# A change to a kernel

A Trainium2 kernel in raw Bass. Each change is traced through the code before it is run; then its result is given, and at the end why.

## The inputs

From the reference program:

~~~python
kernel_name = 'mk_early_fusion_d1_tok_img768_r4_aaea8b'
~~~

The reference program's inputs, by name, type and shape:

~~~text
x: float32 [8, 3, 96, 96]
txt: float32 [8, 128, 192]
L0_tok_proj_w: float32 [192, 768]
L0_tok_proj_b: float32 [192]
L0_tok_pos_embed: float32 [1, 36, 192]
L0_attn_e: float32 [2, 512, 192]
L0_attn_p: float32 [2, 512, 192]
L0_attn_ln_w: float32 [192]
L0_attn_W_qk: float32 [12, 192]
L0_attn_W_o: float32 [192, 2304]
L0_attn_wte: float32 [50257, 192]
L0_ffn_ln_w: float32 [192]
L0_ffn_w_router: float32 [192, 16]
L0_ffn_wi: float32 [16, 192, 768]
L0_ffn_wo: float32 [16, 768, 192]
~~~

## The kernel

This version passes the check below. Parts that the changes do not touch are left out, as marked.

~~~python
import numpy as np
import concourse.bass as bass
from concourse import mybir
from contextlib import ExitStack
NBATCH, SEQ, EMB, HEADS = 8, 164, 192, 12
IMG = 36
EF = 2 * IMG
SA = 128
SB = SEQ - SA
EC = 96
E0, E1 = 128, EMB - 128
HB = 3
# ... lines 13 to 16 left out
SLOTS = NBATCH + NBT
# ... lines 18 to 21 left out
NSLOT = 4
VOCAB = 50257
WR = 14
# ... lines 25 to 47 left out
GROUPS = [(0, 8), (8, 9), (9, 10), (10, 11)]
STAGE = [(0, 9), (9, SLOTS)]
def program(nc, patches, projw, projb, pos, txtA, txtB, txtBp, wqk, lnw, lnc, wte, wo_attn,
# ... lines 51 to 57 left out
    with ctx:
# ... lines 59 to 62 left out
        def sem(name):
            return ctx.enter_context(nc.semaphore(name))
# ... lines 65 to 70 left out
        H = sb("H", [128, SLOTS, EMB])
        hB = sb("hB", [SB, NBATCH, EMB])
# ... lines 73 to 76 left out
        wr_sb = sb("wr_sb", [EC, 2, EXP])
        rstd = sb("rstd", [128, 2, NBATCH])
        nmr = sb("nmr", [128, 2, NBATCH])
# ... lines 80 to 82 left out
        zT = sb("zT", [EC, 2, SEQ])
        w2 = sb("w2", [EC, 2, HEADS])
        Awf = sb("AwA", [128, 2 * HEADS * SA])
        AwA, AwB = Awf[0:EC, :].rearrange("p (k h s) -> p k h s", k=2, h=HEADS), sb("AwB", [EC, 2, HEADS, SB])
        PA, PB = sb("PA", [128, HEADS, SA]), sb("PB", [HB * SB, NG, SEQ])
        PTA = [sb(f"PTA{x}", [128, HEADS, SA], f32r) for x in "HL"]
        PTB0, PTB1 = ([sb(f"PTB{i}{x}", [128, HEADS, SB], f32r) for x in "HL"] for i in range(2))
        negmax, lsum, rn = sb("negmax", [128, 16]), sb("lsum", [128, 16]), sb("rn", [128, 16])
        rinv = sb("rinv", [128, 16])
        oTA, oTB = sb("oTA", [128, WCH, SA]), sb("oTB", [128, WCH, NBATCH * SB])
        wbuf = sb("wbuf", [128, WBUF * WR * EMB])
        wchunk = [wbuf[:, i * WR * EMB:(i + 1) * WR * EMB] for i in range(WBUF)]
        WIN, WON = 2 * FC * 128, FC * EMB
        wx = [sb(f"wx{q}", [128, WIN + WON]) for q in range(NSLOT)]
        wi_sb = [w[0:EC, 0:WIN].rearrange("p (k c m) -> p k c m", k=2, c=FC) for w in wx]
        wo_x = [w[:, WIN:WIN + WON].rearrange("p (c e) -> p c e", c=FC) for w in wx]
        wtail = sb("wtail", [WTAIL, EMB])
        plain = wx[0][:, :]
        psums = wx[1][:, 0:WPLAIN * EMB]
# ... lines 102 to 111 stand in the diff
        nT = wbuf[0:EC, 0:2 * SLOTS * 128].rearrange("p (k n) -> p k n", k=2)
        pay = sb("pay", [128, SLOTS, DW])
        payf = pay[:, :, :].rearrange("p j w -> p (j w)")
        mat32 = payf[:, 0:NMAT * 128]
        norm, base = pay[:, :, D_X:D_X + EMB], pay[:, :, D_BASE:D_BASE + EMB]
        drow = H[:, :, :]
        xb = [Awf[0:T, q * DW:(q + 1) * DW] for q in range(XBUF)]
        ysb = [paf[0:T, p * EMB:(p + 1) * EMB] for p in range(2)]
        yrow = [sb(f"yrow{p}", [T, 1], i32) for p in range(2)]
        xT = paf[0:EC, 2 * EMB:2 * EMB + 2 * T].rearrange("p (k n) -> p k n", k=2)
        hT = Awf[:, XBUF * DW:XBUF * DW + FC * T].rearrange("p (c n) -> p c n", c=FC)
        fst = sb("fst", [128, SLOTS, 6])
        fmv = sb("fmv", [128, SLOTS, 2])
        var = sb("var", [128, 2, SLOTS])
        rsq, nwt = sb("rsq", [128, 2, SLOTS]), sb("nwt", [128, 2, SLOTS])
# ... lines 127 to 142 left out
        ln96, one = sb("ln96", [EC, 2]), sb("one", [128, 1])
# ... lines 144 to 146 left out
        bS = [pb("bS0"), pb("bS1")]
        bT = [pb("bT0"), pb("bT1")]
        bO = [pb("bO0"), pb("bO1")]
        bE = pb("bE")
        bJ = pb("bJ")
        cst_in, cst2_in, mat_in, pat_in, txt_in, hb_in, pos_in, w_in, late_in, wo_in = (sem(n) for n in
            ("cst_in", "cst2_in", "mat_in", "pat_in", "txt_in", "hb_in", "pos_in", "w_in", "late_in", "wo_in"))
        wte_in = [sem(f"wte_in{i}") for i in range(WBUF)]
        wte_first = sem("wte_first")
        plain_in, plain_used = sem("plain_in"), sem("plain_used")
# ... lines 157 to 163 stand in the diff
        t_ready, t_used = sem("t_ready"), sem("t_used")
        o_ready, o_used, e_ready, e_used = (sem(n) for n in ("o_ready", "o_used", "e_ready", "e_used"))
        j_ready, j_used, jb_ready = sem("j_ready"), sem("j_used"), sem("jb_ready")
        acc_ready, avg_sum, avg_ready, c_ready, c_used = (sem(n) for n in ("acc_ready", "avg_sum", "avg_ready", "c_ready", "c_used"))
        tl_used, vl_ready, vz_ready = (sem(n) for n in ("tl_used", "vl_ready", "vz_ready"))
        rinv_ready, w2_ready = sem("rinv_ready"), sem("w2_ready")
        var_ready, pow_ready, basepar_ready, base_ready = (sem(n) for n in ("var_ready", "pow_ready", "basepar_ready", "base_ready"))
        norm_ready, nT_sum, nT_ready, lg_ready, le_ready, lx_ready = (sem(n) for n in
            ("norm_ready", "nT_sum", "nT_ready", "lg_ready", "le_ready", "lx_ready"))
        oh_ready, rank_ready, kp_ready, grank_ready, pos_ready, tab_ready = (sem(n) for n in
            ("oh_ready", "rank_ready", "kp_ready", "grank_ready", "pos_ready", "tab_ready"))
        jb_used, hc_ready = sem("jb_used"), sem("hc_ready")
        be_ready, be_row = sem("be_ready"), sem("be_row")
        ohz_ready, zero_ready, zero_done, scattered = sem("ohz_ready"), sem("zero_ready"), sem("zero_done"), sem("scattered")
        wi_in, wox_in = ([sem(f"{n}{p}") for p in range(NSLOT)] for n in ("wi_in", "wox_in"))
        x_in = [sem(f"x_in{q}") for q in range(XBUF)]
        xT_sum, xT_ready = sem("xT_sum"), sem("xT_ready")
        h0_sum, h1_sum, h0_ready, h1_ready, y_sum, y_ready = (sem(n) for n in
            ("h0_sum", "h1_sum", "h0_ready", "h1_ready", "y_sum", "y_ready"))
        y_out = [sem(f"y_out{p}") for p in range(2)]
        drop_ready, drop_out, pool_seq, ones_ready = (sem(n) for n in ("drop_ready", "drop_out", "pool_seq", "ones_ready"))
        even_stored, odd_stored = sem("even_stored"), sem("odd_stored")
        def is0(b):
            return isinstance(b, int) and b == 0
# ... lines 188 to 204 left out
        def pt_round(q, x, bank):
            if q < 3:
                return PTA[x][:, 4 * q:4 * q + 4, :], bank[:, 0:4 * SA].rearrange("p (h s) -> p h s", h=4)
            if q == 3:
                return PTB0[x][:, :, :], bank[:, 0:HEADS * SB].rearrange("p (h s) -> p h s", h=HEADS)
            return PTB1[x][0:SB, :, :], bank[0:SB, 0:HEADS * SB].rearrange("p (h s) -> p h s", h=HEADS)
        def o_round(b, g):
            if g < 3:
                return oTA[:, 4 * g:4 * g + 4, :], bO[g % 2][:, 0:4 * SA].rearrange("p (h s) -> p h s", h=4)
            return oTB[:, 0:HEADS, ds(b * SB, SB)], bO[1][:, 0:HEADS * SB].rearrange("p (h s) -> p h s", h=HEADS)
        def e_round(b, g):
            if g < 3:
                return oTA[:, HEADS + 2 * g:HEADS + 2 * g + 2, :], bE[:, 0:2 * SA].rearrange("p (h s) -> p h s", h=2)
            return oTB[:, HEADS:WCH, ds(b * SB, SB)], bE[:, 0:6 * SB].rearrange("p (h s) -> p h s", h=6)
# ... lines 219 to 223 left out
        BANK = (1, 0, 0, 1, 0)
# ... lines 225 to 229 left out
        def _(sp):
            def plain_loads(sp):
                for n in range(WPLAIN):
                    if n:
                        sp.wait_ge(plain_used, 4 * n)
# ... lines 235 to 245 stand in the diff
            sp.dma_start(H[0:BP, NBATCH:SLOTS, :], txtBp).then_inc(late_in, 16)
            sp.dma_start(cst2[:], cst2_d[:, 0:C_MAT]).then_inc(cst2_in, 16)
            sp.dma_start(wtail[:], wte[VOCAB - WTAIL:VOCAB, :]).then_inc(wtail_in, 16)
            sp.dma_start(mat32, cst2_d[:, C_MAT:NCST2]).then_inc(mat_in, 16)
            plain_loads(sp)
            for w in wte_in:
                sp.wait_ge(w, 16 * ((WCHUNKS - WPLAIN) // WBUF - 1))
            sp.wait_ge(zero_ready, 1)
            for n in range(XROWS // (ZB * T)):
                sp.dma_start(xd[n * ZB * T:(n + 1) * ZB * T, :].rearrange("(p n) e -> p n e", n=ZB),
                             zeros[0:T, :].unsqueeze(1).to_broadcast([T, ZB, DW])).then_inc(zero_done, 16)
            def weights(e, q):
                sp.dma_start(wi_sb[q], wi[ds(e, 1)].rearrange("x p k c m -> (x p) k c m")).then_inc(wi_in[q], 16)
                sp.dma_start(wo_x[q], wo[ds(e, 1)].rearrange("x p c e -> (x p) c e")).then_inc(wox_in[q], 16)
            for q in range(2, NSLOT):
                weights(q, q)
            sp.wait_ge(acc_ready, 1)
            for q in range(2):
                weights(q, q)
            sp.wait_ge(scattered, 16 * SLOTS)
            for q in range(XBUF - 1):
                rows(sp, q, q)
            nb = count_blocks(sp)
            def block_loads(i, q, extra):
                b = i * XBUF + q
                if extra:
                    with sp.If(b + NSLOT < nb):
                        e = sp.value_load(beI[0:1, ds(b + NSLOT - EXP, 1)], min_val=0, max_val=EXP - 1)
                        sp.wait_ge(y_sum, b + 1)
                        weights(e, q)
                else:
                    sp.wait_ge(y_sum, b + 1)
# ... lines 278 to 285 left out
            with sp.If(EXP < nb):
                block_loads(EXP // XBUF - 1, XBUF - 1, True)
                with sp.Fori(EXP // XBUF, (MAXB + XBUF - 1) // XBUF) as i:
                    for q in range(XBUF):
                        with sp.If(i * XBUF + q + 1 < nb):
                            block_loads(i, q, True)
            sp.wait_ge(y_out[0], (nb + 1) // 2 * 16)
            sp.sem_inc(even_stored, 1)
            sp.wait_ge(y_out[1], nb // 2 * 16)
            sp.sem_inc(odd_stored, 1)
            sp.wait_ge(drop_out, 16 * SLOTS)
        @block.gpsimd
        def _(pool):
# ... lines 299 to 310 left out
            pool.wait_ge(pool_step, 2)
            nc.gpsimd.memset(zeros[:, D_ROW:D_ROW + 1], float(BIG)).then_inc(zero_ready, 1)
            def rsqrt(y, x, k):
# ... lines 314 to 320 stand in the diff
                    hs, ss, dst = (slice(4 * g, 4 * g + 4), slice(0, SA), AwA) if g < 3 else (slice(0, HEADS), slice(SA, SEQ), AwB)
                    for k in ks:
                        o = dst[:, k, hs, :]
                        nc.gpsimd.tensor_tensor(o, zT[:, k, ss].unsqueeze(1).to_broadcast(list(o.shape)),
                                                w2[:, k, hs].unsqueeze(2).to_broadcast(list(o.shape)),
                                                ALU.mult).then_inc(aw_ready, 1)
            def add_wte(c, s, before):
                if is0(before):
# ... lines 329 to 332 left out
                pool.dma_start(wchunk[s], wv[:, ds(c, 1), :].rearrange("p c x -> p (c x)"), accum_op=ALU.add,
                               max_dma_last_dim=WR * EMB * 4 // 2).then_inc(wte_in[s], 16)
            def add_wte_nth(i, r):
                add_wte(6 * i + r + WBUF, r % 2, 3 * i + r // 2)
            def normalise(b, rounds=range(SPR)):
                for r in rounds:
                    pool.wait_ge(rn_ready, SPR * b + r + 1)
                    if r < 3:
                        t, q = PA[:, 4 * r:4 * r + 4, :], rn[:, 4 * r:4 * r + 4]
                    else:
                        q0 = 2 * (r - 3)
# ... lines 344 to 357 stand in the diff
                    if r is not None and k < 3:
                        add_wte_nth(i, r + k)
                    if k == 0:
                        weigh(b + 1, t_before(b, "z") + 1, (0, 1), (0, 1))
                    elif k == 1:
                        weigh(b + 1, t_before(b, "z") + 1, (0, 1), (2,))
# ... lines 364 to 366 left out
                    elif k == 2:
                        normalise(b + 1, (1,))
                        weigh(b + 1, t_before(b, "z") + 1, (0, 1), (3,))
# ... lines 370 to 373 left out
            def add_mean():
                pool.wait_ge(c_used, 1)
                pool.wait_ge(j_used, NBATCH - 2)
                nc.gpsimd.tensor_tensor(H[:, 0:NBATCH, :], H[:, 0:NBATCH, :], cN[:, :].unsqueeze(1).to_broadcast([128, NBATCH, EMB]),
# ... lines 378 to 384 stand in the diff
            iteration(NBATCH - 2, 0, None)
            normalise(LAST, range(3, SPR))
            for g in range(1, len(GROUPS)):
# ... lines 388 to 397 left out
            for B, (k0, k1) in enumerate(STAGE):
                pool.wait_ge(pos_ready, B + 1)
                pool.wait_ge(base_ready, k1)
                for j in range(k0, k1):
# ... lines 402 to 409 left out
                pool.sem_inc(pool_seq, 1)
                to_out(ysb[q % 2], yrow[q % 2][:, 0:1], y_out[q % 2])
            for_blocks(pool, nb, block_step)
# ... lines 413 to 419 stand in the diff
                act.dma_start(dst, src).then_inc(w_in, 16)
            for dst, src in ((lncol[:], lnc), (flnb[:], flnw), (wr_sb[:], wrt)):
                act.dma_start(dst, src).then_inc(late_in, 16)
            act.wait_ge(cst_in, 16)
# ... lines 424 to 435 stand in the diff
                                     ACT.Copy).then_inc(t_used, 1)
            def values(b):
                act.wait_ge(z_ready, 2 * (b + 1))
                if not is0(b):
                    act.wait_ge(e_ready, 4 * b)
                for v, z, n in ((vA, zA, 128), (vB, zB, SB)):
                    nc.scalar.activation(v[0][0:n, 0:E0], z[0:n, 0:E0], ACT.Copy)
                    nc.scalar.activation(v[0][0:n, E0 + E1:E0 + 2 * E1], z[0:n, E0:EMB], ACT.Copy).then_inc(v_ready, 1)
            def exps(b, rounds):
                for r in rounds:
                    act.wait_ge(max_ready, SPR * b + r + 1)
                    bank = bS[r % 2]
                    if r < 3:
                        for j in range(4):
                            h = 4 * r + j
                            last = nc.scalar.activation(PA[:, h, :], bank[:, j * SA:(j + 1) * SA], ACT.Exp,
                                                        bias=negmax[:, h:h + 1], accum_out=lsum[:, h:h + 1])
                    else:
                        for j in range(2):
                            q = 2 * (r - 3) + j
                            last = nc.scalar.activation(PB[:, q, :], bank[0:HB * SB, j * SEQ:(j + 1) * SEQ], ACT.Exp,
                                                        bias=negmax[0:HB * SB, 12 + q:13 + q],
                                                        accum_out=lsum[0:HB * SB, 12 + q:13 + q])
                    last.then_inc(exp_ready, 1)
            def t_copy(b, q):
                act.wait_ge(t_ready, t_before(b, q) + 1)
                dst, src = pt_round(q, 0, bT[BANK[q]])
                nc.scalar.activation(dst, src, ACT.Copy).then_inc(t_used, 1)
            def o_copy(b, g):
                act.wait_ge(o_ready, 4 * b + g + 1)
                dst, src = o_round(b, g)
                nc.scalar.activation(dst, src, ACT.Copy, scale=lncol[:, 0:1]).then_inc(o_used, 1)
# ... lines 468 to 488 left out
            act.wait_ge(w2_ready, 1)
            act.wait_ge(t_used, 1)
            for h in range(HEADS):
# ... lines 492 to 497 stand in the diff
            act.wait_ge(late_in, 16 * 4)
            iteration(0)
            iteration(1)
            act.wait_ge(mat_in, 16)
            nc.scalar.activation(mat[:, :, :].rearrange("p m s -> p (m s)"), mat32, ACT.Copy).then_inc(mat_ready, 1)
            with act.Fori(2, LAST) as b:
                iteration(b)
            def bases(g):
                act.wait_ge(basepar_ready, g + 1)
                for k in range(*GROUPS[g]):
                    nc.scalar.activation(base[:, k, :], H[:, ORD[k], :], ACT.Identity, bias=nmb[:, k:k + 1],
                                         scale=rsq1[:, k:k + 1]).then_inc(base_ready, 1)
            def nt_copy(done, k, j0, bank):
                act.wait_ge(nT_sum, done)
                nc.scalar.activation(nT[:, k, j0 * 128:(j0 + 4) * 128], bank[0:EC, 0:512], ACT.Copy).then_inc(nT_ready, 1)
            def nt_slot(done, j, bank):
                act.wait_ge(nT_sum, done)
                nc.scalar.activation(nT[:, :, j * 128:(j + 1) * 128], bank[0:EC, 0:256].rearrange("p (k n) -> p k n", k=2),
                                     ACT.Copy).then_inc(nT_ready, 1)
            def lx_exp(B):
                k0, k1 = STAGE[B]
                act.wait_ge(le_ready, B + 1)
                nc.scalar.activation(lx[:, k0:k1, :], lg[:, k0:k1, :], ACT.Exp).then_inc(lx_ready, 1)
# ... lines 521 to 544 left out
            def hidden(b):
                act.wait_ge(h0_sum, b + 1)
                nc.scalar.activation(hT[:, 0:4, :], bO[0][:, 0:4 * T].rearrange("p (c n) -> p c n", c=4), ACT.Relu).then_inc(h0_ready, 1)
# ... lines 548 to 572 left out
        def _(dve):
            chain = [0]
            def link(ins):
                chain[0] += 1
                ins.then_inc(dve_step, 1)
                dve.wait_ge(dve_step, chain[0])
            def newton(x, y, t):
                link(nc.vector.tensor_tensor(t, y, y, ALU.mult))
                link(nc.vector.tensor_tensor(t, t, x, ALU.mult))
                link(nc.vector.tensor_scalar(t, t, -0.5, 1.5, ALU.mult, ALU.add))
                link(nc.vector.tensor_tensor(y, y, t, ALU.mult))
            nc.vector.memset(ones[:], 1.0).then_inc(ones_ready, 1)
            nc.vector.memset(one[:], 1.0)
            nc.vector.memset(oneX[:], 1.0)
            nc.vector.memset(H[BP:128, NBATCH:SLOTS, :], 0.0).then_inc(ohz_ready, 1)
            link(nc.vector.memset(mv[:, :, :, :].rearrange("p a b c -> p (a b c)"), 1.0))
# ... lines 589 to 611 stand in the diff
                link(last)
                for b in range(b0, b1):
                    last = nc.vector.bn_aggr(mv[:, 0, b, :], st6[:, 0, b, :])
                link(last)
                nc.vector.tensor_scalar(nmr[:, :, b0:b1], mv[:, :, b0:b1, 1], 1.0 + eps, eps * eps, ALU.mult, ALU.add).then_inc(var_ready, 1)
            def factors(b0, b1, k):
                x, y, t = nmr[:, :, b0:b1], rstd[:, :, b0:b1], nwz[:, :, b0:b1]
                dve.wait_ge(pow_ready, k)
# ... lines 620 to 629 stand in the diff
                nc.vector.tensor_scalar(zB[0:SB, :], hB[:, ds(b, 1), :].rearrange("p b e -> p (b e)"), rstd[0:SB, 1, ds(b, 1)],
                                        nmr[0:SB, 1, ds(b, 1)], ALU.mult, ALU.add).then_inc(z_ready, 1)
            def row_max(b, r):
                dve.wait_ge(score_ready, SPR * b + r + 1)
                if r < 3:
                    nc.vector.tensor_reduce(negmax[:, 4 * r:4 * r + 4], bS[r % 2][:, :].rearrange("p (h s) -> p h s", h=4),
                                            X, ALU.max, negate=True).then_inc(max_ready, 1)
                else:
                    q = 12 + 2 * (r - 3)
                    nc.vector.tensor_reduce(negmax[0:HB * SB, q:q + 2], bS[r % 2][0:HB * SB, 0:2 * SEQ].rearrange("p (h s) -> p h s", h=2),
                                            X, ALU.max, negate=True).then_inc(max_ready, 1)
            def row_factor(b, r):
                dve.wait_ge(exp_ready, SPR * b + r + 1)
                n, q0, q1, c = (128, 4 * r, 4 * r + 4, C_NA) if r < 3 else (HB * SB, 6 + 2 * r, 8 + 2 * r, C_NB)
# ... lines 644 to 646 left out
            def t_low(b, q):
                dve.wait_ge(t_used, t_before(b, q) + 1)
                dst, src = pt_round(q, 1, bT[BANK[q]])
                nc.vector.tensor_tensor(dst, src, pt_round(q, 0, bT[0])[0], ALU.subtract).then_inc(tl_used, 1)
# ... lines 651 to 654 left out
            def value_low(b):
                dve.wait_ge(v_ready, 2 * (b + 1))
                for v, z, n in ((vA, zA, 128), (vB, zB, SB)):
# ... lines 658 to 661 left out
            def plain_sum(b, k):
                dve.wait_ge(plain_in, 16 * (b + 1))
                q = slice(k * EMB // 4, (k + 1) * EMB // 4)
                nc.vector.tensor_reduce(psums.rearrange("p (n e) -> p n e", e=EMB)[:, ds(b, 1), q].rearrange("p n e -> p (n e)"),
                                        plain.rearrange("p (r e) -> p e r", e=EMB)[:, q, :], X, ALU.add).then_inc(plain_used, 1)
            def wo_sum(i):
                c = ds(i * WSC, WSC)
                nc.vector.tensor_reduce(ws[:, 0, c], wo_sb[:, 0:HEADS, c].rearrange("p h e -> p e h"), X, ALU.add)
                nc.vector.tensor_reduce(ws[:, 1, c], wo_sb[:, HEADS:WCH, c].rearrange("p h e -> p e h"), X, ALU.add).then_inc(ws_ready, 1)
            def plain_total():
                dve.wait_ge(plain_used, 4 * WPLAIN)
                dve.wait_ge(wtail_in, 16)
                link(nc.vector.tensor_reduce(wsum[:, :], psums.rearrange("p (n e) -> p e n", e=EMB), X, ALU.add))
                link(nc.vector.tensor_tensor(wsum[0:WTAIL, :], wsum[0:WTAIL, :], wtail[:, :], ALU.add))
            def slot_total(s):
                dve.wait_ge(wte_in[s], 16 * ((WCHUNKS - WPLAIN) // WBUF - 1))
                for k in range(2):
                    q = slice(k * EMB // 2, (k + 1) * EMB // 2)
                    last = nc.vector.tensor_reduce(wfold[:, q], wchunk[s].rearrange("p (r e) -> p e r", e=EMB)[:, q, :], X, ALU.add)
                link(last)
                last = nc.vector.tensor_tensor(wsum[:, :], wsum[:, :], wfold[:, :], ALU.add)
# ... lines 683 to 686 left out
            def residual_b(i):
                dve.wait_ge(jb_ready, i + 1)
                j = NBATCH + i
                nc.vector.tensor_tensor(H[0:BP, j, :], JBANK[i][0:BP, 0:EMB], H[0:BP, j, :], ALU.add).then_inc(jb_used, 1)
                dve.wait_ge(jb_used, i + 1)
            def residual(b):
                dve.wait_ge(j_ready, b + 1)
                row = H[:, ds(b, 1), :].rearrange("p b e -> p (b e)")
# ... lines 695 to 703 stand in the diff
                                    w2[:, 0, :].unsqueeze(2).to_broadcast([EC, HEADS, SB]), ALU.mult).then_inc(awB0_ready, 1)
# ... lines 705 to 716 stand in the diff
                row_max(b, 4)
                row_factor(b, 3)
                row_factor(b, 4)
            def iteration(b):
                t_low(b, 0)
                t_low(b, 1)
                b_rows(b)
                e_copy(b, 0)
                t_low(b, 2)
                e_copy(b, 1)
# ... lines 727 to 732 stand in the diff
                t_low(b, 4)
                row_max(b + 1, 1)
                plain_sum(b, 2)
# ... lines 736 to 743 left out
                if not is0(b):
# ... lines 745 to 750 left out
            def mean():
                dve.wait_ge(avg_sum, 1)
                nc.vector.tensor_scalar(avg[:, :], bJ[:, 0:2], 1.0 / VOCAB, None, ALU.mult).then_inc(avg_ready, 1)
            def mean_rows():
                dve.wait_ge(c_ready, 1)
                link(nc.vector.tensor_copy(cS[:, :], bJ[:, 0:EMB]))
                nc.vector.tensor_scalar(cN[:, :], bJ[:, 0:EMB], cst[:, C_NA:C_NA + 1], -1.0, ALU.mult, ALU.mult).then_inc(c_used, 1)
                for i in range(NBT):
                    last = nc.vector.scalar_tensor_tensor(H[:, NBATCH + i, :], cS[:, :], cst[:, C_NBP + i:C_NBP + i + 1],
                                                          H[:, NBATCH + i, :], ALU.mult, ALU.add)
                link(last)
            def row_stats(k0, k1):
                for k in range(k0, k1):
                    last = nc.vector.bn_stats(fst[:, k, :], H[:, ORD[k], :])
                link(last)
            def variance(g):
                k0, k1 = GROUPS[g]
                for k in range(k0, k1):
                    last = nc.vector.bn_aggr(fmv[:, k, :], fst[:, k, :])
                link(last)
                v = fmv[:, k0:k1, 1]
                link(nc.vector.tensor_scalar(var[:, 0, k0:k1], v, 1e-5, None, ALU.add))
# ... lines 773 to 779 stand in the diff
                    last = nc.vector.tensor_scalar(norm[:, k, :], H[:, ORD[k], :], fmv[:, k, 0:1], rsq[:, 1, k:k + 1],
                                                   ALU.subtract, ALU.mult)
                link(last)
            def weighted(g):
                k0, k1 = GROUPS[g]
                nc.vector.tensor_tensor(norm[:, k0:k1, :], norm[:, k0:k1, :],
                                        flnb[:, :].unsqueeze(1).to_broadcast([128, k1 - k0, EMB]), ALU.mult).then_inc(norm_ready, 1)
                link(nc.vector.tensor_scalar(rsq1[:, k0:k1], rsq[:, 0, k0:k1], 1.0, None, ALU.add))
                nc.vector.scalar_tensor_tensor(nmb[:, k0:k1], fmv[:, k0:k1, 0], -1.0, rsq[:, 0, k0:k1], ALU.mult,
# ... lines 789 to 795 left out
            def routed(B):
                (k0, k1), s = STAGE[B], STAGE[B][1] - STAGE[B][0]
                bc = [128, s, EXP]
                dve.wait_ge(lg_ready, B + 1)
                logits = bS[1][:, k0 * EXP:k1 * EXP].rearrange("p (j x) -> p j x", j=s)
                em = cst2[:, C_EM:C_EM + EXP].unsqueeze(1).to_broadcast(bc)
                l, t = part(lg, B), part(l1, B)
                link(nc.vector.tensor_reduce(part(lmax, B), logits, X, ALU.max))
                nc.vector.tensor_tensor(l, logits, part(lmax, B).unsqueeze(2).to_broadcast(bc), ALU.subtract).then_inc(le_ready, 1)
# ... lines 805 to 809 left out
                nc.vector.tensor_tensor(part(oh, B), em, part(lidx, B).unsqueeze(2).to_broadcast(bc), ALU.is_equal).then_inc(oh_ready, 1)
# ... lines 811 to 822 left out
            def place(B):
# ... lines 824 to 837 left out
                if B:
                    link(nc.vector.tensor_tensor(bex[:, :], cum[:, :, :].rearrange("p t x -> p (t x)"),
                                                 cst2[:, C_BI:C_BI + 1].to_broadcast([128, 2 * EXP]), ALU.is_le))
                    nc.vector.tensor_reduce(beC[:, :], bex[:, :], X, ALU.add).then_inc(be_ready, 1)
# ... lines 842 to 856 left out
                nc.vector.tensor_tensor(part(posI, B), part(drop, B), part(posF, B), ALU.add).then_inc(pos_ready, 1)
# ... lines 858 to 936 left out
            nc.vector.tensor_scalar(nbI[:, 0:1], cum[0:1, 1, EXP - 1:EXP], 1.0 / T, EXP + 0.25, ALU.mult, ALU.add).then_inc(tab_ready, 1)
            dve.wait_ge(base_ready, SLOTS)
            for j in range(SLOTS):
                n = 128 if ORD[j] < NBATCH else BP
                nc.vector.scalar_tensor_tensor(drow[0:n, ORD[j], :], norm[0:n, j, :], pay[0:n, j, D_RP:D_RP + 1], base[0:n, j, :], ALU.mult, ALU.add)
            link(nc.vector.scalar_tensor_tensor(dropF[:, :], kept[:, :], float(BIG), pay[:, :, D_ROW], ALU.mult, ALU.add))
            nc.vector.tensor_copy(dropI[:, :], dropF[:, :]).then_inc(drop_ready, 1)
            def xt_copy(b):
                dve.wait_ge(xT_sum, b + 1)
                nc.vector.tensor_copy(xT, bT[1][0:EC, 0:2 * T].rearrange("p (k n) -> p k n", k=2)).then_inc(xT_ready, 1)
            nb = count_blocks(dve)
            xt_copy(0)
            def block_step(i, q):
                b, p = i * XBUF + q, q % 2
                dve.wait_ge(h1_sum, b + 1)
                nc.vector.tensor_scalar(hT[:, 4:6, :], bO[1][:, 0:2 * T].rearrange("p (c n) -> p c n", c=2), 0.0, None,
                                        ALU.max).then_inc(h1_ready, 1)
                xt_copy(b + 1)
                if q >= 2 or not is0(i):
# ... lines 956 to 958 left out
                nc.vector.scalar_tensor_tensor(ysb[p], bE[0:T, 0:EMB], xb[q][:, D_RP:D_RP + 1], xb[q][:, D_BASE:D_BASE + EMB],
                                               ALU.mult, ALU.add).then_inc(y_ready, 1)
            for_blocks(dve, nb, block_step)
        @block.tensor
        def _(pe):
            SPLIT = ((0, 0), (1, 0), (0, 1))
            def mm(o, l, r, start=True, stop=True):
                return nc.tensor.matmul(o, l, r, start=start, stop=stop, skip_group_check=True)
            def stay_warm(bank, n):
# ... lines 968 to 995 stand in the diff
            def z_transpose(b, par):
                pe.wait_ge(z_ready, 2 * (b + 1))
                pe.wait_ge(cst_in, 16)
                for k in range(2):
                    nc.tensor.transpose(bT[par][0:EC, k * SEQ:k * SEQ + SA], zA[:, k * EC:(k + 1) * EC], ident)
                    last = nc.tensor.transpose(bT[par][0:EC, k * SEQ + SA:k * SEQ + SA + 128], zB[:, k * EC:(k + 1) * EC], ident)
                last.then_inc(t_ready, 1)
            def score(b, r, first=False):
                bank = bS[r % 2]
                if is0(b):
                    pe.wait_ge(aw0_ready, min(r + 1, 3))
                    pe.wait_ge(aw_ready, min(r + 1, 4))
                    if r >= 3:
                        pe.wait_ge(awB0_ready, 1)
                else:
                    pe.wait_ge(aw_ready, 8 * b - 4 + min(2 * r + 2, 8))
                if not first:
                    pe.wait_ge(exp_ready, SPR * b + max(r - 1, 0))
                if r < 3:
                    mm(bank[:, :].rearrange("p (h s) -> p h s", h=4), idb[:, :], mask4, True, False)
                    for j in range(4):
                        for k in range(2):
                            last = mm(bank[:, j * SA:(j + 1) * SA], AwA[:, k, 4 * r + j, :], zT[:, k, 0:SA], False, k == 1)
                else:
                    mm(bank[0:HS, 0:2 * SEQ].rearrange("p (h s) -> p h s", h=2), idb[0:HS, 0:HS], mask2, True, False)
                    for j in range(2):
                        q = 2 * (r - 3) + j
                        for k in range(2):
                            last = mm(bank[0:HS, j * SEQ:(j + 1) * SEQ], AwB[:, k, HB * q:HB * (q + 1), :].rearrange("p h s -> p (h s)"), zT[:, k, :], False, k == 1)
                last.then_inc(score_ready, 1)
            def p_transpose(b, q):
# ... lines 1027 to 1034 left out
                bank = bT[BANK[q]]
                if q < 3:
                    for j in range(4):
                        last = nc.tensor.transpose(bank[:, j * SA:(j + 1) * SA], PA[:, 4 * q + j, :], ident)
                else:
                    for g in range(NG):
                        if q == 3:
                            last = nc.tensor.transpose(bank[:, g * HS:(g + 1) * HS], PB[:, g, 0:SA], ident[0:HS, 0:HS])
                        else:
                            last = nc.tensor.transpose(bank[0:SB, g * HS:(g + 1) * HS], PB[:, g, SA:SEQ], ident[0:HS, 0:HS])
                last.then_inc(t_ready, 1)
            def value(b, g):
# ... lines 1047 to 1053 stand in the diff
                elif g > 1:
                    pe.wait_ge(o_used, 4 * b + g - 1)
                pe.wait_ge(tl_used, 5 * b + (g + 1 if g < 3 else 5))
                o = bO[g % 2]
                for i, (x, y) in enumerate(SPLIT):
                    if g < 3:
                        last = mm(o[:, :].rearrange("p (h s) -> p h s", h=4), vA[x][:, 0:E0], PTA[y][:, 4 * g:4 * g + 4, :], i == 0, i == 2)
                    else:
                        oo = o[:, 0:HEADS * SB].rearrange("p (h s) -> p h s", h=HEADS)
                        mm(oo, vA[x][:, 0:E0], PTB0[y][:, :, :], i == 0, False)
                        last = mm(oo, vB[x][:, 0:E0], PTB1[y][:, :, :], False, i == 2)
                last.then_inc(o_ready, 1)
                if g or not is0(b):
                    pe.wait_ge(e_used, 4 * b + g)
                for odd in range(2):
                    part = slice(E0 + (1 - odd) * E1, E0 + (3 - odd) * E1)
                    for i, (x, y) in enumerate(SPLIT):
                        first, final = odd == 0 and i == 0, odd == 1 and i == 2
                        if g < 3:
                            last = mm(bE[:, 0:2 * SA].rearrange("p (h s) -> p h s", h=2), vA[x][:, part],
                                      PTA[y][:, 4 * g + odd:4 * g + 4:2, :], first, final)
                        else:
                            ee = bE[:, 0:6 * SB].rearrange("p (h s) -> p h s", h=6)
                            mm(ee, vA[x][:, part], PTB0[y][:, odd:HEADS:2, :], first, False)
                            last = mm(ee, vB[x][:, part], PTB1[y][:, odd:HEADS:2, :], False, final)
                last.then_inc(e_ready, 1)
            def project(b, c0, c1):
                if c0 == 0:
                    pe.wait_ge(wo_in, 16)
                    if not is0(b):
# ... lines 1084 to 1086 left out
                for c in range(c0, c1):
                    last = mm(bJ[:, 0:EMB], oTA[:, c, :], wo_sb[:, c, :], c == 0, c == WCH - 1)
                if c1 == WCH:
                    last.then_inc(j_ready, 1)
            def b_scores(b):
                score(b, 3)
                score(b, 4)
            def start(b):
                p_transpose(b, 0)
                if is0(b):
                    score(b, 3)
                    p_transpose(b, 1)
                    score(b, 4)
# ... lines 1100 to 1111 stand in the diff
                mm(bJ[:, 0:1], wsum[:, 0:E0], one[:, :])
                mm(bJ[0:E1, 1:2], wsum[:, E0:EMB], one[:, :])
                mm(bJ[E1:128, 1:2], wsum[:, E0:EMB], one[:, :]).then_inc(avg_sum, 1)
            def mean_projected():
                pe.wait_ge(avg_ready, 1)
                pe.wait_ge(ws_ready, NBATCH - 2)
                for k in range(2):
                    last = mm(bJ[:, 0:EMB], avg[:, k:k + 1].to_broadcast([128, 128]), ws[:, k, :], k == 0, k == 1)
                last.then_inc(c_ready, 1)
            def project_b(i, c0=0, c1=WCH):
# ... lines 1122 to 1127 left out
                for c in range(c0, c1):
                    last = mm(JBANK[i][0:BP, 0:EMB], oTB[:, c, i * BP:(i + 1) * BP], wo_sb[:, c, :], c == 0, c == WCH - 1)
                if c1 == WCH:
                    last.then_inc(jb_ready, 1)
            def iteration(b, final=False):
                start(b)
                if final:
                    project_b(0)
# ... lines 1136 to 1142 stand in the diff
                    pe.wait_ge(jb_used, 2)
                value(b, 0)
                p_transpose(b, 2)
                if final:
# ... lines 1147 to 1150 left out
                score(b + 1, 0)
# ... lines 1152 to 1156 left out
                score(b + 1, 1)
                value(b, 3)
                project(b, 4, 10)
                score(b + 1, 2)
# ... lines 1161 to 1165 left out
            def logits(j0, j1, done):
                pe.wait_ge(nT_ready, done)
                for j in range(j0, j1):
                    for k in range(2):
                        last = mm(bS[1][:, j * EXP:(j + 1) * EXP], nT[:, k, j * 128:(j + 1) * 128], wr_sb[:, k, :], k == 0, k == 1)
# ... lines 1171 to 1252 left out
            mm(bS[0][0:1, 0:MAXB], beC[:, 0:1], ident[:, 0:MAXB]).then_inc(be_row, 1)
# ... lines 1254 to 1261 left out
            def block_step(i, q):
# ... lines 1263 to 1265 left out
                for c in range(FC):
                    bank, cc = (bO[0], c) if c < 4 else (bO[1], c - 4)
# ... lines 1268 to 1348 left out
~~~

## The check

Each version is built for the chip and then run in the instruction-level simulator with its race detector on. The run must end, and the outputs must be finite and agree with the reference within bounds. A version can fail by a data race, a semaphore race, a deadlock, NaN or inf, wrong values, a read of memory that it has not written, or a refusal by the build. The simulator fills memory that was never written with NaN and refuses most reads of bytes that still belong to an earlier tile.

## Change 1, to the kernel above

~~~diff
--- before.py
+++ after.py
@@ -102,10 +102,10 @@
         WSC = EMB // (NBATCH - 2)
         wfold = wx[1][:, WPLAIN * EMB:(WPLAIN + 1) * EMB]
         cS, cN = sb("cS", [128, EMB]), sb("cN", [128, EMB])
-        pat_sb = Awf[:, 0:6 * 288].rearrange("p (k n) -> p k n", k=6)
-        pw_sb = Awf[:, 1728:1728 + 6 * EMB].rearrange("p (k e) -> p k e", k=6)
+        pat_sb = wx[2][:, 0:6 * 288].rearrange("p (k n) -> p k n", k=6)
+        pw_sb = wx[3][:, 0:6 * EMB].rearrange("p (k e) -> p k e", k=6)
         paf = PA[:, :, :].rearrange("p h s -> p (h s)")
-        embT = paf[0:EC, 0:576].rearrange("p (k n) -> p k n", k=2)
+        embT = wx[3][0:EC, 6 * EMB:6 * EMB + 576].rearrange("p (k n) -> p k n", k=2)
         posb, pbb = cS[0:IMG, :], cN[0:IMG, :]
         st6 = sb("st6", [128, 2, NBATCH, 6])
         mv = sb("mv", [128, 2, NBATCH, 2])
@@ -157,7 +157,7 @@
         wtail_in, wte_added, dve_step, pool_step = (sem(n) for n in ("wtail_in", "wte_added", "dve_step", "pool_step"))
         emb_ready, embT_ready, tok_ready, tok_added = (sem(n) for n in ("emb_ready", "embT_ready", "tok_ready", "tok_added"))
         z_ready, v_ready, aw_ready, aw0_ready, awB0_ready = (sem(n) for n in ("z_ready", "v_ready", "aw_ready", "aw0_ready", "awB0_ready"))
-        ws_ready = sem("ws_ready")
+        ws_ready, txt2_in = sem("ws_ready"), sem("txt2_in")
         bf_ready, mat_ready = sem("bf_ready"), sem("mat_ready")
         score_ready, max_ready, exp_ready, rn_ready, p_ready = (sem(n) for n in
             ("score_ready", "max_ready", "exp_ready", "rn_ready", "p_ready"))
@@ -235,11 +235,13 @@
                     sp.dma_start(plain, wv[:, WCHUNKS - WPLAIN + n, :]).then_inc(plain_in, 16)
             sp.dma_start(pw_sb, projw).then_inc(pat_in, 16)
             sp.dma_start(pat_sb, patches).then_inc(pat_in, 16)
-            sp.dma_start(H[IMG:128, 0:NBATCH, :], txtA).then_inc(txt_in, 16)
+            sp.dma_start(hB[:], txtB).then_inc(hb_in, 16)
+            sp.dma_start(H[IMG:128, 0:2, :], txtA[:, 0:2, :], max_dma_last_dim=EMB * 4).then_inc(txt_in, 16)
+            sp.dma_start(H[IMG:128, 2:NBATCH, :], txtA[:, 2:NBATCH, :], max_dma_last_dim=6 * EMB).then_inc(txt2_in, 16)
             sp.wait_ge(cst_in, 16)
             sp.wait_ge(hb_in, 16)
             sp.wait_ge(pos_in, 32)
-            sp.wait_ge(txt_in, 16)
+            sp.wait_ge(txt2_in, 16)
             sp.dma_start(wo_sb[:, :, :], wo_attn).then_inc(wo_in, 16)
             for s in range(WBUF):
                 sp.dma_start(wchunk[s], wv[:, s, :]).then_inc(wte_first, 16)
@@ -314,7 +316,8 @@
                 pool.wait_ge(var_ready, k)
                 nc.gpsimd.tensor_tensor(y, x, mhalf[0:y.shape[0], 0:x.shape[1] * x.shape[2]].rearrange("p (a b) -> p a b", a=2),
                                         ALU.pow).then_inc(pow_ready, 1)
-            rsqrt(rstd[:, :, 0:2], nmr[:, :, 0:2], 1)
+            for b in range(2):
+                rsqrt(rstd[:, :, b:b + 1], nmr[:, :, b:b + 1], b + 1)
             def weigh(b, n, ks, gs=range(4)):
                 pool.wait_ge(t_used, n)
                 for g in gs:
@@ -344,14 +347,13 @@
                         t, q = PB[:, q0:q0 + 2, :], rn[0:HB * SB, 12 + q0:14 + q0]
                     nc.gpsimd.tensor_tensor(t, t, q.unsqueeze(2).to_broadcast(list(t.shape)), ALU.mult).then_inc(p_ready, 1)
             pool.wait_ge(w2_ready, 1)
-            weigh(0, 1, (1,), range(3))
-            rsqrt(rstd[:, :, 2:NBATCH], nmr[:, :, 2:NBATCH], 2)
-            weigh(0, 1, (1,), (3,))
+            weigh(0, 1, (1,))
             normalise(0, range(1))
             add_wte(2, 0, 0)
             normalise(0, range(1, 2))
             add_wte(3, 1, 0)
             normalise(0, range(2, 3))
+            rsqrt(rstd[:, :, 2:NBATCH], nmr[:, :, 2:NBATCH], 3)
             def iteration(b, i, r):
                 normalise(b, range(3, SPR))
                 for k in range(4):
@@ -378,7 +380,7 @@
                                         ALU.add).then_inc(hc_ready, 1)
             def ffn_rsqrt(g):
                 k0, k1 = GROUPS[g]
-                rsqrt(rsq[:, :, k0:k1], var[:, :, k0:k1], 3 + g)
+                rsqrt(rsq[:, :, k0:k1], var[:, :, k0:k1], 4 + g)
             with pool.Fori(0, (NBATCH - 2) // 2) as i:
                 iteration(2 * i, i, 2)
                 iteration(2 * i + 1, i, 5)
@@ -413,7 +415,6 @@
         @block.scalar
         def _(act):
             act.dma_start(cst[:], cst_d).then_inc(cst_in, 16)
-            act.dma_start(hB[:], txtB).then_inc(hb_in, 16)
             for dst, src in ((posb, pos), (pbb, projb)):
                 act.dma_start(dst, src).then_inc(pos_in, 16)
             for dst, src in ((w2[:], wqk), (ln96[:], lnw)):
@@ -424,12 +425,10 @@
             nc.scalar.activation(idb[:], ident, ACT.Copy).then_inc(bf_ready, 1)
             nc.scalar.activation(maskA[:], cst[:, C_MA:C_MA + SA], ACT.Copy).then_inc(bf_ready, 1)
             nc.scalar.activation(maskB[:], cst[:, C_MB:C_MB + SEQ], ACT.Copy).then_inc(bf_ready, 1)
-            act.wait_ge(emb_ready, 1)
-            nc.scalar.activation(embT[:, :, 0:EF], bT[1][0:EC, 0:256].rearrange("p (k n) -> p k n", k=2)[:, :, 0:EF],
-                                 ACT.Copy).then_inc(embT_ready, 1)
-            for k in range(2):
-                act.wait_ge(emb_ready, k + 2)
+            def emb_copy(k):
+                act.wait_ge(emb_ready, k + 1)
                 nc.scalar.activation(embT[:, k, EF:NBATCH * IMG], bO[k][0:EC, EF:NBATCH * IMG], ACT.Copy).then_inc(embT_ready, 1)
+            emb_copy(0)
             def zt_copy(n, par):
                 act.wait_ge(t_ready, n)
                 nc.scalar.activation(zT[:, :, :], bT[par][0:EC, 0:2 * SEQ].rearrange("p (k s) -> p k s", k=2),
@@ -492,6 +491,7 @@
                 last = nc.scalar.activation(AwA[:, 0, h, :], zT[:, 0, 0:SA], ACT.Copy, scale=w2[:, 0, h:h + 1])
                 if h % 4 == 3:
                     last.then_inc(aw0_ready, 1)
+            emb_copy(1)
             act.wait_ge(vz_ready, 9)
             values(0)
             exps(0, range(3))
@@ -589,23 +589,27 @@
             eps = 1e-5
             def add_patches(j):
                 dve.wait_ge(tok_ready, j + 1)
-                bank = (bT[0], bE, bJ, bO[1])[j]
-                nc.vector.tensor_tensor(H[0:IMG, 2 * j:2 * j + 2, :],
-                                        bank[0:IMG, 0:2 * EMB].rearrange("p (b e) -> p b e", b=2),
-                                        posb.unsqueeze(1).to_broadcast([IMG, 2, EMB]), ALU.add).then_inc(tok_added, 1)
+                b, m = (j, 1) if j < 2 else (2 * (j - 1), 2)
+                bank = (bT[1], bS[1], bE, bJ, bO[1])[j]
+                nc.vector.tensor_tensor(H[0:IMG, b:b + m, :],
+                                        bank[0:IMG, 0:m * EMB].rearrange("p (b e) -> p b e", b=m),
+                                        posb.unsqueeze(1).to_broadcast([IMG, m, EMB]), ALU.add).then_inc(tok_added, 1)
                 dve.wait_ge(tok_added, j + 1)
-            dve.wait_ge(hb_in, 16)
-            for b in range(NBATCH):
-                last = nc.vector.bn_stats(st6[0:SB, 1, b, :], hB[:, b, :])
-            link(last)
-            for b in range(NBATCH):
-                nc.vector.bn_aggr(mv[0:SB, 1, b, :], st6[0:SB, 1, b, :])
+            def text_stats(b0, b1):
+                for b in range(b0, b1):
+                    last = nc.vector.bn_stats(st6[0:SB, 1, b, :], hB[:, b, :])
+                link(last)
+                for b in range(b0, b1):
+                    last = nc.vector.bn_aggr(mv[0:SB, 1, b, :], st6[0:SB, 1, b, :])
+                link(last)
             dve.wait_ge(pos_in, 16 * 2)
             link(nc.vector.tensor_tensor(posb, posb, pbb, ALU.add))
             dve.wait_ge(w_in, 16 * 2)
             link(nc.vector.tensor_tensor(w2[:, :, :], w2[:, :, :], ln96[:, :].unsqueeze(2).to_broadcast([EC, 2, HEADS]), ALU.mult))
             link(nc.vector.tensor_tensor(w2[:, :, :], w2[:, :, :], w2[:, :, :], ALU.mult))
             nc.vector.tensor_scalar(w2[:, :, :], w2[:, :, :], float(EMB) ** -0.5, None, ALU.mult).then_inc(w2_ready, 1)
+            dve.wait_ge(hb_in, 16)
+            text_stats(0, 2)
             def variances(b0, b1):
                 for b in range(b0, b1):
                     last = nc.vector.bn_stats(st6[:, 0, b, :], H[:, b, :])
@@ -620,10 +624,12 @@
                 newton(x, y, t)
                 link(nc.vector.tensor_scalar(x, mv[:, :, b0:b1, 0], -1.0, None, ALU.mult))
                 link(nc.vector.tensor_tensor(x, x, y, ALU.mult))
+            dve.wait_ge(txt_in, 16)
             add_patches(0)
-            dve.wait_ge(txt_in, 16)
-            variances(0, 2)
-            factors(0, 2, 1)
+            variances(0, 1)
+            add_patches(1)
+            variances(1, 2)
+            factors(0, 1, 1)
             def z(b):
                 nc.vector.tensor_scalar(zA[:, :], H[:, ds(b, 1), :].rearrange("p b e -> p (b e)"), rstd[:, 0, ds(b, 1)],
                                         nmr[:, 0, ds(b, 1)], ALU.mult, ALU.add).then_inc(z_ready, 1)
@@ -695,9 +701,8 @@
                 nc.vector.tensor_tensor(row, bJ[:, 0:EMB], row, ALU.add).then_inc(j_used, 1)
             dve.wait_ge(vz_ready, 3)
             z(0)
-            for j in range(1, 4):
-                add_patches(j)
-            variances(2, NBATCH)
+            text_stats(2, NBATCH)
+            factors(1, 2, 2)
             row_max(0, 0)
             dve.wait_ge(t_used, 1)
             nc.vector.tensor_tensor(AwB[:, 0, :, :], zT[:, 0, SA:SEQ].unsqueeze(1).to_broadcast([EC, HEADS, SB]),
@@ -705,12 +710,16 @@
             row_max(0, 1)
             row_factor(0, 0)
             value_low(0)
+            add_patches(2)
             row_factor(0, 1)
             row_max(0, 2)
             dve.wait_ge(t_ready, 1)
             z(1)
+            add_patches(3)
+            add_patches(4)
             row_factor(0, 2)
-            factors(2, NBATCH, 2)
+            dve.wait_ge(txt2_in, 16)
+            variances(2, NBATCH)
             dve.wait_ge(late_in, 16 * 4)
             def b_rows(b):
                 row_max(b, 3)
@@ -727,6 +736,8 @@
                 e_copy(b, 2)
                 plain_sum(b, 0)
                 row_max(b + 1, 0)
+                if is0(b):
+                    factors(2, NBATCH, 3)
                 plain_sum(b, 1)
                 t_low(b, 3)
                 row_factor(b + 1, 0)
@@ -773,7 +784,7 @@
                 nc.vector.tensor_scalar(var[:, 1, k0:k1], v, 1.0 + 1e-6, 1e-11, ALU.mult, ALU.add).then_inc(var_ready, 1)
             def row_scales(g):
                 k0, k1 = GROUPS[g]
-                dve.wait_ge(pow_ready, 3 + g)
+                dve.wait_ge(pow_ready, 4 + g)
                 newton(var[:, :, k0:k1], rsq[:, :, k0:k1], nwt[:, :, k0:k1])
             def centre(k0, k1):
                 for k in range(k0, k1):
@@ -968,28 +979,25 @@
                 for _ in range(n):
                     mm(bank[:, :], ones[:, :], ones[:, :].unsqueeze(1).to_broadcast([128, 4, 128]))
             pe.wait_ge(ones_ready, 1)
-            stay_warm(bS[0], 14)
+            stay_warm(bS[0], 17)
             pe.wait_ge(pat_in, 32)
             def embed(o, k2, n0, n1):
                 for k in range(6):
                     last = mm(o, pw_sb[:, k, k2 * EC:(k2 + 1) * EC], pat_sb[:, k, n0:n1], k == 0, k == 5)
                 return last
+            def embed_rows(b):
+                for k in range(6):
+                    last = mm((bT[1], bS[1])[b][0:IMG, 0:EMB], pat_sb[:, k, b * IMG:(b + 1) * IMG], pw_sb[:, k, :], k == 0, k == 5)
+                last.then_inc(tok_ready, 1)
             def token_transpose(j):
-                bank = (bT[0], bE, bJ, bO[1])[j]
+                bank = (bE, bJ, bO[1])[j - 1]
                 for c in range(4):
                     b, k = 2 * j + c // 2, c % 2
                     last = nc.tensor.transpose(bank[0:IMG, c * EC:(c + 1) * EC], embT[:, k, b * IMG:(b + 1) * IMG], ident[0:EC, 0:EC])
                 last.then_inc(tok_ready, 1)
-            embed(bT[1][0:EC, 0:EF], 0, 0, EF)
-            embed(bT[1][0:EC, 128:128 + EF], 1, 0, EF).then_inc(emb_ready, 1)
+            embed_rows(0)
+            embed_rows(1)
             embed(bO[0][0:EC, EF:NBATCH * IMG], 0, EF, NBATCH * IMG).then_inc(emb_ready, 1)
-            pe.wait_ge(cst_in, 16)
-            pe.wait_ge(embT_ready, 1)
-            token_transpose(0)
-            embed(bO[1][0:EC, EF:NBATCH * IMG], 1, EF, NBATCH * IMG).then_inc(emb_ready, 1)
-            pe.wait_ge(embT_ready, 3)
-            for j in range(1, 4):
-                token_transpose(j)
             HS = HB * SB
             mask4 = maskA[:, :].unsqueeze(1).to_broadcast([128, 4, SA])
             mask2 = maskB[0:HS, :].unsqueeze(1).to_broadcast([HS, 2, SEQ])
@@ -1047,7 +1055,7 @@
                 if g == 0:
                     pe.wait_ge(vl_ready, 2 * (b + 1))
                     if is0(b):
-                        pe.wait_ge(tok_added, 4)
+                        pe.wait_ge(tok_added, 5)
                         pe.wait_ge(vz_ready, 9)
                     else:
                         pe.wait_ge(o_used, 4 * b)
@@ -1100,12 +1108,17 @@
                 else:
                     p_transpose(b, 1)
                     b_scores(b)
-            stay_warm(bS[0], 6)
+            stay_warm(bS[0], 3)
             z_transpose(0, 0)
-            stay_warm(bS[0], 6)
+            embed(bO[1][0:EC, EF:NBATCH * IMG], 1, EF, NBATCH * IMG).then_inc(emb_ready, 1)
             pe.wait_ge(bf_ready, 3)
-            for r in range(3):
-                score(0, r, r < 2)
+            score(0, 0, True)
+            pe.wait_ge(embT_ready, 2)
+            pe.wait_ge(tok_added, 2)
+            for j in range(1, 4):
+                token_transpose(j)
+            score(0, 1, True)
+            score(0, 2)
             def wte_mean():
                 pe.wait_ge(acc_ready, 1)
                 pe.wait_ge(j_used, NBATCH - 2)
@@ -1136,7 +1149,7 @@
                     project_b(1)
                 pe.wait_ge(tl_used, 5 * b + 1)
                 if is0(b):
-                    pe.wait_ge(tok_added, 4)
+                    pe.wait_ge(tok_added, 5)
                 z_transpose(b + 1, 1)
                 if final:
                     wte_mean()
~~~

### Trace

1. The hunks, in order.
- `pat_sb` moves to `wx[2]`, `pw_sb` to `wx[3]`, `embT` to `wx[3]` columns 1152 to 1727.
- New semaphore `txt2_in`.
- SP loads `hB`, then `txtA` in two DMAs (slots 0:2 and 2:8), and waits `txt2_in`.
- Pool: two one-batch `rsqrt` calls (1, 2), one joined `weigh`, `rsqrt(...,3)` after `normalise(0, 2)`, FFN numbers 4+g.
- ACT: the `hB` load goes; `emb_copy(0)` comes early, `emb_copy(1)` after the `AwA` copies.
- DVE: five `add_patches`, split `text_stats`, `variances` and `factors`; the last `factors` sits in iteration 0.
- PE: `embed_rows` into `bT[1]` and `bS[1]`; token transposes after `score(0, 0)`; the `tok_added` waits go from 4 to 5.

2. Do the new views fit? `hT` uses chunks 0:4 and 4:6, so FC is 6. WIN is 2\*6\*128 = 1536 and WON 1152, so `wx` is 2688 wide. `pat_sb` takes 6\*288 = 1728. `pw_sb` takes 0:1152 and `embT` 1152:1728. These are disjoint and inside the row. `wx` has 128 partitions and `sb`'s default type, as `Awf` had. No SBUF is added.

3. Who overwrites `wx[2]` and `wx[3]`? SP's `weights(q, q)` for q = 2, 3, with no direct wait on PE. Before it, `plain_loads` waits `plain_used >= 4 * n`. The first such value needs DVE's `plain_sum(0, ·)`, which in program order follows `add_patches(4)` and its wait for `tok_ready` 5. That increment is on the last token transpose, behind all `embed_rows` and both `embed` calls. The Trainium skill's TensorE page states that matmuls start and complete in program order, so every read of `pat_sb`, `pw_sb` and `embT` has finished. WPLAIN's value is left out, but the rest of SP's path also waits for the late `wte_in` counts, which Pool issues from its iterations. `plain` and `psums` are in `wx[0]` and `wx[1]`, not touched here. ACT's `embT` writes, while PE may still read `pw_sb`, hit other columns.

4. Is each `embT` column read also written? `emb_copy(k)` writes EF:288, that is 72 to 287. `token_transpose(j)`, j = 1..3, reads b = 2j + c//2, so 2..7, columns 72 to 287. The unwritten 0 to 71 are never read; batches 0 and 1 come from `embed_rows`.

5. Are the `embed_rows` operands legal and right? The stationary operand is `pat_sb[:, k, 36 columns]`, the moving one `pw_sb[:, k, :]` with 192 columns, and the output is `[0:36, 0:192]` in one bank: tokens by features, summed over six chunks with start on k = 0. That equals the transposed form used for the others. `add_patches` at j = 0, 1 takes b = j, m = 1; at j = 2, 3, 4 b = 2, 4, 6, m = 2, banks `bE`, `bJ`, `bO[1]`. The transposes use `(bE, bJ, bO[1])[j - 1]` for the same batches. They match.

6. PSUM reuse. `bS[1]` is read by `add_patches(1)`; `score(0, 1, True)` waits for no exp, but PE has `wait_ge(tok_added, 2)` ahead of it. That also covers `bT[1]` before `p_transpose(0, 0)` (BANK[0] = 1). `bO[1]`: the second `embed` fills it, `emb_copy(1)` reads it, and `embT_ready >= 2` precedes `token_transpose(3)`. `bO[0]` is freed by the same wait. `bE` and `bO[1]` are read by DVE before `value(0, 0)` passes `tok_added` 5, and `project` follows it. `stay_warm(bS[0], 3)` touches a bank no other engine is reading yet. No bank is left open to two engines.

7. Removed waits. PE loses its own `cst_in` wait, but `z_transpose` keeps `pe.wait_ge(cst_in, 16)` and precedes every transpose. `hb_in` still has one DMA, now on SP, and DVE waits before `text_stats(0, 2)`. DVE waits `txt_in` before `variances(0, 1)` reads slot 0, and `txt2_in` before `variances(2, NBATCH)`. One DMA increments each semaphore.

8. The DMA split: `max_dma_last_dim=EMB * 4` is 768, `6 * EMB` is 1152. In bytes, 1536 = 2\*768 and 4608 = 4\*1152; in elements, 384 and 1152 need no cut. Either reading divides evenly.

9. The variance chain. `var_ready` goes to 1 and 2 at `variances(0, 1)` and `(1, 2)`, to 3 at `(2, 8)`, then 4+g. Pool's `rsqrt` waits 1, 2, 3, 4+g; DVE waits `pow_ready` 1, 2, 3 and 4+g in `row_scales`. They agree. With one column, `mhalf` is 0:2 viewed as `[128, 2, 1]`, equal to x. Could `rsqrt` on batch 1 race with `factors(0, 1, 1)`? They touch different batch columns of `nmr` and `rstd`, and `factors(1, 2, 2)` waits for `pow_ready` 2. Rows past SB of the text half keep the memset 1.0; `text_stats` links before `variances`.

10. Are `z` inputs ready? `z(0)` uses column 0 after the linked `factors(0, 1, 1)`. `z(1)` comes after `factors(1, 2, 2)`, and its rewrite of `zA` follows `value_low(0)` (v_ready 2) and `t_ready` 1, so ACT and PE are done. The place of the next `z` is in left-out lines after `plain_sum(b, 2)`; the printed part of `iteration(0)` has `factors(2, NBATCH, 3)` earlier. That DVE calls `iteration(0)` with an int is not printed, though ACT does and `is0` is used so.

11. Is there a cycle? PE stops at `embT_ready` 2: ACT needs `t_used` 1, `w2_ready`, then `emb_ready` 2, which PE issued before `score(0, 0)`. `score(0, 0)` needs `aw0_ready` 1, given inside the head loop before `emb_copy(1)`, and `aw_ready` 1 from Pool after `rsqrt` 2, which needs `tok_ready` 2, already issued. DVE's `row_max(0, 0)` needs only `score(0, 0)`. `row_max(0, 1)` needs `score(0, 1)`, after transposes that depend on ACT alone and on `tok_added` 2. `score(0, 2)` waits `exp_ready` 1, from `row_max(0, 0)`. `add_patches(2)` comes after `value_low(0)`, with its transposes already issued.

12. Pool's `rsqrt(..., 3)` after `normalise(0, 2)`: `rn_ready` 3 comes from `row_factor(0, 2)`, then `variances(2, 8)` gives `var_ready` 3, with no Pool result needed between. DVE's iteration 0 reaches `pow_ready` 3 after `e_copy(0, 2)`, which needs `value(0, 2)`, so `p_ready` up to 3 and `tok_added` 5, all earlier on Pool and DVE. It does need `score(0, 3)` and `(0, 4)`, fed by `AwB` from the joined `weigh` and `awB0_ready`, all issued before. No cycle closes.

13. Weighing. No fault was found in the printed lines. The riskiest new access is the later weight DMA over `pat_sb` and `embT`, closed by the `plain_used` wait behind `add_patches(4)`; next is `score(0, 1)` over `bS[1]`, closed by `pe.wait_ge(tok_added, 2)`. What stays open is the left-out tail of DVE's iteration. The forecast is a pass.

Verdict before the run: it passes the check (chance of passing: 82 in 100).

### Result

The version passed the check. It also gave the right result on a Trainium2 chip.

## Why change 1 passed

A near version failed with a semaphore race:

~~~text
SemaphoreRace: DVE (I-1380) waits for semaphore $104 txt_in >= 16, which can be met by SP (I-55) (incremented it to 16) and also by SP (I-58) (incremented it to 64): on hardware the wait may pass after either.
~~~

From that version to this one (the hunks that bear on the fault; 4 others are left out):

~~~diff
--- before.py
+++ after.py
@@ -158,5 +158,5 @@
         emb_ready, embT_ready, tok_ready, tok_added = (sem(n) for n in ("emb_ready", "embT_ready", "tok_ready", "tok_added"))
         z_ready, v_ready, aw_ready, aw0_ready, awB0_ready = (sem(n) for n in ("z_ready", "v_ready", "aw_ready", "aw0_ready", "awB0_ready"))
-        ws_ready = sem("ws_ready")
+        ws_ready, txt2_in = sem("ws_ready"), sem("txt2_in")
         bf_ready, mat_ready = sem("bf_ready"), sem("mat_ready")
         score_ready, max_ready, exp_ready, rn_ready, p_ready = (sem(n) for n in
@@ -237,10 +237,10 @@
             sp.dma_start(pat_sb, patches).then_inc(pat_in, 16)
             sp.dma_start(hB[:], txtB).then_inc(hb_in, 16)
-            for b in range(0, NBATCH, 2):
-                sp.dma_start(H[IMG:128, b:b + 2, :], txtA[:, b:b + 2, :]).then_inc(txt_in, 16)
+            sp.dma_start(H[IMG:128, 0:2, :], txtA[:, 0:2, :], max_dma_last_dim=EMB * 4).then_inc(txt_in, 16)
+            sp.dma_start(H[IMG:128, 2:NBATCH, :], txtA[:, 2:NBATCH, :], max_dma_last_dim=6 * EMB).then_inc(txt2_in, 16)
             sp.wait_ge(cst_in, 16)
             sp.wait_ge(hb_in, 16)
             sp.wait_ge(pos_in, 32)
-            sp.wait_ge(txt_in, 16 * 4)
+            sp.wait_ge(txt2_in, 16)
             sp.dma_start(wo_sb[:, :, :], wo_attn).then_inc(wo_in, 16)
             for s in range(WBUF):
@@ -719,5 +719,5 @@
             add_patches(4)
             row_factor(0, 2)
-            dve.wait_ge(txt_in, 16 * 4)
+            dve.wait_ge(txt2_in, 16)
             variances(2, NBATCH)
             dve.wait_ge(late_in, 16 * 4)
~~~

The easiest place to break is the split text load. DVE now starts `variances(0, 1)` when only `H[IMG:128, 0:2, :]` is needed, while the load of slots 2 to 7 may still be in flight. The passing version gives each load its own semaphore: `.then_inc(txt_in, 16)` for slots 0:2 and `.then_inc(txt2_in, 16)` for the rest. `dve.wait_ge(txt_in, 16)` can then be met only by the load it means, and `dve.wait_ge(txt2_in, 16)` guards `variances(2, NBATCH)`.

In the near version four DMAs raise `txt_in`, and the early wait for 16 is a partial count. The message names that wait (I-1380) and says that I-55 (to 16) and I-58 (to 64) can both meet it; these are likely the first and last of the four loads.

The deciding rule is in the message and in the Trainium skill's DMA page: DMAs in flight that share a semaphore can fill each other's count. On HWDGE the issuing sequencer writes 16 − k at once, and k must divide the slowest dimension. The destination has 92 partitions, so by that rule k is at most 4. Two issued loads would give at least 24 before any data lands. That is harm on a chip by the page; no chip run of the near version is shown.

The trace in hindsight. Step 7 decided the real risk: it pairs `txt_in` with `variances(0, 1)`, `txt2_in` with `variances(2, NBATCH)`, and notes "One DMA increments each semaphore". It stated the fact without the rule that makes it matter, namely that completions of a second load could fill the first wait's count. Steps 3, 10 and 12 leaned on left-out lines: WPLAIN's value, the tail of DVE's iteration, and the waits in `p_transpose`. The pass shows that none of these broke this version under the check.

To carry over. When one load is split so that a consumer can start on its first part, check that the early wait's semaphore is raised by that part's DMA alone, or that each increment the wait does not count is ordered after the wait or after the increments it counts; a partial count on a semaphore shared by DMAs in flight does not say which of them landed.
